# Reordering of the projection stage: the shared feed-forward moves ahead of the remaining Q/K chunks and the V projection, on all engines

A Trainium2 kernel in raw Bass, reviewed for correctness before it was run.

## The reference

~~~python
import numpy as np
import jax
import jax.numpy as jnp
def _softmax(x, axis=-1):
    return jax.nn.softmax(x, axis=axis)
def _gelu(x):
    return jax.nn.gelu(x, approximate=True)
def _silu(x):
    return jax.nn.silu(x)
def _sigmoid(x):
    return jax.nn.sigmoid(x)
def _layernorm(x, axis=-1, eps=1e-05):
    m = jnp.mean(x, axis=axis, keepdims=True)
    v = jnp.var(x, axis=axis, keepdims=True)
    return (x - m) / jnp.sqrt(v + eps)
def _scatter_add(tgt, idx, src, axis=0):
    return tgt.at[idx].add(src)
def _segment_sum(src, seg, n):
    return jax.ops.segment_sum(src, seg, n)
kernel_name = 'mk_prb_d1_jaxref_r4_c44b06'
def setup_inputs(seed: int=0):
    np.random.seed(seed)
    _w = jnp.asarray
    def _L0_attn_setup():
        import jax, jax.numpy as jnp
        import numpy as np
        B, T, D = (4, 512, 256)
        H, Dh = (16, 64)
        key = jax.random.key(seed)
        ks = jax.random.split(key, 5)
        std_qkv = float(np.sqrt(2.0 / (Dh * D)))
        std_o = float(np.sqrt(2.0 / (D * Dh)))
        return {'x': jax.random.normal(ks[0], (B, T, D), dtype=jnp.float32), 'W_Q': jax.random.normal(ks[1], (H, Dh, D), dtype=jnp.float32) * std_qkv, 'b_Q': jnp.zeros((H, Dh), dtype=jnp.float32), 'W_K': jax.random.normal(ks[2], (H, Dh, D), dtype=jnp.float32) * std_qkv, 'b_K': jnp.zeros((H, Dh), dtype=jnp.float32), 'W_V': jax.random.normal(ks[3], (H, Dh, D), dtype=jnp.float32) * std_qkv, 'b_V': jnp.zeros((H, Dh), dtype=jnp.float32), 'W_O': jax.random.normal(ks[4], (H, D, Dh), dtype=jnp.float32) * std_o, 'b_O': jnp.zeros((D,), dtype=jnp.float32)}
    _L0_attn_in = _L0_attn_setup()
    def _L0_ffn_setup():
        import jax, jax.numpy as jnp
        import numpy as np
        E, K, H, I, SI = (32, 8, 256, 128, 512)
        CAP = 512
        LIMIT = 7.0
        SCALE = 2.5
        B, S = (2, 512)
        key = jax.random.key(seed)
        ks = jax.random.split(key, 8)
        s = 0.02
        return {'hidden_states': jax.random.normal(ks[0], (B, S, H), jnp.float32), 'router_weight': jax.random.normal(ks[1], (E, H), jnp.float32) * s, 'e_score_correction_bias': jnp.zeros((E,), jnp.float32), 'gate_up_proj': jax.random.normal(ks[2], (E, 2 * I, H), jnp.float32) * s, 'down_proj': jax.random.normal(ks[3], (E, H, I), jnp.float32) * s, 'shared_gate': jax.random.normal(ks[4], (SI, H), jnp.float32) * s, 'shared_up': jax.random.normal(ks[5], (SI, H), jnp.float32) * s, 'shared_down': jax.random.normal(ks[6], (H, SI), jnp.float32) * s}
    _L0_ffn_in = _L0_ffn_setup()
    _d = {'L0_attn_x': _L0_attn_in['x'], 'L0_attn_W_Q': _L0_attn_in['W_Q'], 'L0_attn_b_Q': _L0_attn_in['b_Q'], 'L0_attn_W_K': _L0_attn_in['W_K'], 'L0_attn_b_K': _L0_attn_in['b_K'], 'L0_attn_W_V': _L0_attn_in['W_V'], 'L0_attn_b_V': _L0_attn_in['b_V'], 'L0_attn_W_O': _L0_attn_in['W_O'], 'L0_attn_b_O': _L0_attn_in['b_O'], 'L0_ffn_router_weight': _L0_ffn_in['router_weight'], 'L0_ffn_e_score_correction_bias': _L0_ffn_in['e_score_correction_bias'], 'L0_ffn_gate_up_proj': _L0_ffn_in['gate_up_proj'], 'L0_ffn_down_proj': _L0_ffn_in['down_proj'], 'L0_ffn_shared_gate': _L0_ffn_in['shared_gate'], 'L0_ffn_shared_up': _L0_ffn_in['shared_up'], 'L0_ffn_shared_down': _L0_ffn_in['shared_down']}
    _x0 = _d['L0_attn_x']
    _d['L0_attn_x'] = jax.random.normal(jax.random.fold_in(jax.random.key(seed), 1), (2, 2048, 256), dtype=_x0.dtype)
    del _x0
    return _d
def reference(L0_attn_x, L0_attn_W_Q, L0_attn_b_Q, L0_attn_W_K, L0_attn_b_K, L0_attn_W_V, L0_attn_b_V, L0_attn_W_O, L0_attn_b_O, L0_ffn_router_weight, L0_ffn_e_score_correction_bias, L0_ffn_gate_up_proj, L0_ffn_down_proj, L0_ffn_shared_gate, L0_ffn_shared_up, L0_ffn_shared_down):
    def _L0_attn_ref(x, W_Q, b_Q, W_K, b_K, W_V, b_V, W_O, b_O):
        import jax, jax.numpy as jnp
        import numpy as np
        B, T, D = (4, 512, 256)
        H, Dh = (16, 64)
        Q = jnp.einsum('btd,hkd->bthk', x, W_Q) + b_Q
        K = jnp.einsum('btd,hkd->bthk', x, W_K) + b_K
        V = jnp.einsum('btd,hkd->bthk', x, W_V) + b_V
        d_head = W_Q.shape[1]
        scores = jnp.einsum('bqhk,bshk->bhqs', Q, K) / jnp.sqrt(jnp.asarray(d_head, x.dtype))
        attn = jax.nn.softmax(scores, axis=-1)
        out_h = jnp.einsum('bhqs,bshk->bqhk', attn, V)
        return jnp.einsum('bqhk,hdk->bqd', out_h, W_O) + b_O
    def _L0_ffn_ref(hidden_states, router_weight, e_score_correction_bias, gate_up_proj, down_proj, shared_gate, shared_up, shared_down):
        import jax, jax.numpy as jnp
        import numpy as np
        E, K, H, I, SI = (32, 8, 256, 128, 512)
        CAP = 512
        LIMIT = 7.0
        SCALE = 2.5
        B, S = (2, 512)
        b, s, _ = hidden_states.shape
        T = b * s
        x = hidden_states.reshape(T, H)
        logits = x.astype(jnp.float32) @ router_weight.astype(jnp.float32).T
        scores = jax.nn.sigmoid(logits)
        _, idx = jax.lax.top_k(scores + e_score_correction_bias, K)
        w = jnp.take_along_axis(scores, idx, axis=1)
        w = w / (w.sum(-1, keepdims=True) + 1e-20) * SCALE
        e_flat = idx.reshape(-1)
        onehot = jax.nn.one_hot(e_flat, E, dtype=jnp.int32)
        pos = jnp.cumsum(onehot, axis=0) - onehot
        pos = jnp.take_along_axis(pos, e_flat[:, None], axis=1)[:, 0]
        keep = pos < CAP
        slot = jnp.where(keep, e_flat * CAP + pos, E * CAP)
        tok = jnp.arange(T * K) // K
        buf = jnp.zeros((E * CAP + 1, H), x.dtype).at[slot].set(x[tok])
        xe = buf[:E * CAP].reshape(E, CAP, H)
        gu = jnp.einsum('ech,eoh->eco', xe, gate_up_proj)
        g, u = (gu[..., :I], gu[..., I:])
        g = jnp.minimum(g, LIMIT)
        u = jnp.clip(u, -LIMIT, LIMIT)
        h = jax.nn.silu(g) * u
        ye = jnp.einsum('eci,ehi->ech', h, down_proj)
        yp = ye.reshape(E * CAP, H)[jnp.minimum(slot, E * CAP - 1)]
        yp = jnp.where(keep[:, None], yp, 0.0) * w.reshape(-1)[:, None]
        routed = jax.ops.segment_sum(yp, tok, num_segments=T).reshape(b, s, H)
        shared = jax.nn.silu(hidden_states @ shared_gate.T) * (hidden_states @ shared_up.T) @ shared_down.T
        return routed + shared
    x = L0_attn_x
    xn = _layernorm(x, axis=-1)
    x = x + _L0_attn_ref(xn, L0_attn_W_Q, L0_attn_b_Q, L0_attn_W_K, L0_attn_b_K, L0_attn_W_V, L0_attn_b_V, L0_attn_W_O, L0_attn_b_O) + _L0_ffn_ref(xn, L0_ffn_router_weight, L0_ffn_e_score_correction_bias, L0_ffn_gate_up_proj, L0_ffn_down_proj, L0_ffn_shared_gate, L0_ffn_shared_up, L0_ffn_shared_down)
    return x
_drawn_inputs = setup_inputs
def setup_inputs(seed=0):
    import zlib
    import numpy as np
    out = dict(_drawn_inputs(seed))
    spreads = {'L0_attn_b_Q': (0.0, 2.0),
     'L0_attn_b_K': (0.0, 2.0),
     'L0_attn_b_V': (0.0, 2.0),
     'L0_attn_b_O': (0.0, 1.339),
     'L0_ffn_e_score_correction_bias': (0.0, 0.8)}
    factors = {'L0_attn_W_Q': 42.611,
     'L0_attn_W_K': 34.998,
     'L0_attn_W_V': 36.1,
     'L0_ffn_router_weight': 8.0,
     'L0_ffn_gate_up_proj': 8.0,
     'L0_ffn_down_proj': 8.0,
     'L0_ffn_shared_gate': 8.0,
     'L0_ffn_shared_up': 8.0,
     'L0_ffn_shared_down': 8.0}
    for name, (base, spread) in spreads.items():
        noise = np.random.default_rng([zlib.crc32(name.encode()), seed]).standard_normal(out[name].shape)
        drawn = base * np.exp(spread * noise) if base else spread * noise
        out[name] = jnp.asarray(drawn.astype(out[name].dtype))
    for name, factor in factors.items():
        out[name] = (out[name] * factor).astype(out[name].dtype)
    return out
~~~

## The kernel before

This version passed the check below.

Parts that the change does not touch are left out, as marked.

~~~python
from contextlib import ExitStack
import concourse.bass as bass
from concourse import mybir
F32 = mybir.dt.float32
F32R = mybir.dt.float32r
BF16 = mybir.dt.bfloat16
U32 = mybir.dt.uint32
ALU = mybir.AluOpType
ACT = mybir.ActivationFunctionType
AX = mybir.AxisListType
P = 128
B, T, D = 2, 2048, 256
TOK = B * T
NT = TOK // P
DK = D // P
H, DH = 16, 64
E, K = 32, 8
I, SI = 128, 512
CAP = 512
LIMIT, SCALE, EPS = 7.0, 2.5, 1e-5
CH = 512
NC = TOK // CH
TPC = CH // P
NS = T // P
SLOTS = E * CAP
# ... lines 26 to 34 left out
class Memory:
    def __init__(self, nc, stack, tag):
        self.nc, self.stack, self.tag = nc, stack, tag
    def sb(self, name, shape, dt=F32):
        return self.stack.enter_context(self.nc.sbuf_tensor(f"{self.tag}_{name}", shape, dt))
    def ps(self, name, shape, dt=F32):
        return self.stack.enter_context(self.nc.psum_tensor(f"{self.tag}_{name}", shape, dt))
    def sem(self, name):
        return self.stack.enter_context(self.nc.semaphore(f"{self.tag}_{name}"))
    def sems(self, name, n):
        return [self.sem(f"{name}{i}") for i in range(n)]
def project_and_route(nc, io, scr, keep):
    with ExitStack() as stack:
# ... lines 48 to 128 left out
        base_stored = m.sem("base_stored")
        sp_waits, pool_waits = m.sem("sp_waits"), m.sem("pool_waits")
        block = stack.enter_context(nc.Block())
        XG = NT // 4
        ZR = SLOTS // P // 4
        N_WEIGHTS = 11
        ROUTED = 2
        COUNTS_AT = 7
# ... lines 137 to 140 left out
        def _(sp):
            sp.dma_start(wr[:, :, :], io["wr"]).then_inc(wr_loaded, 16)
            for g in range(4):
                sp.dma_start(x_sb[:, g * XG:(g + 1) * XG, :],
                             io["x"][g * XG * P:(g + 1) * XG * P, :].rearrange("(t p) d -> p t d", p=P)
                             ).then_inc(x_loaded[g], 16)
            for dst, src in ((wq, io["wq"]), (wk, io["wk"]), (wv, io["wv"]), (wg, io["wg"]),
                             (wu, io["wu"]), (wd, io["wd"])):
                sp.dma_start(dst[:, :, :], src).then_inc(weights_loaded, 16)
            sp.dma_start(bq[:, :], io["bq"]).then_inc(weights_loaded, 16)
            sp.dma_start(bk[:, :], io["bk"]).then_inc(weights_loaded, 16)
            sp.dma_start(bv[:, :], io["bv"].partition_broadcast(P)).then_inc(weights_loaded, 16)
            sp.dma_start(bo[:, :], io["bo"].partition_broadcast(P)).then_inc(weights_loaded, 16)
            sp.dma_start(eb[:, :], io["eb"].partition_broadcast(P)).then_inc(weights_loaded, 16)
            sp.wait_ge(zero_made, 1)
            for g in range(ZR):
                sp.dma_start(scr["xbuf"].rearrange("(g p r) d -> g p (r d)", p=P, r=4)[g], zeros[:, :]
                             ).then_inc(zero_stored, 16)
            sp.dma_start(scr["ye"][SLOTS:SLOTS + P, :], zeros[:, 0:D]).then_inc(zero_stored, 16)
            def store_qk(c):
                for n, u, is_key, pair in qk_units(c):
                    dst = scr["k" if is_key else "q"]
                    wait_apart(sp, qk_lo, n + 1, sp_waits)
                    for part, src in ((0, part_hi), (1, part_lo)):
                        sp.dma_start(dst[part, pair * P:(pair + 1) * P, bass.ds(c * CH, CH)],
                                     src[:, u % 4, :].bitcast(F32)).then_inc(qk_stored[u % 4], 16)
            with sp.Fori(0, NC) as c:
                store_qk(c)
            for t in range(NT):
                for half in range(2):
                    n = 2 * t + half
                    wait_apart(sp, v_lo, n + 1, sp_waits)
                    sp.dma_start(scr["v"][half * 8:half * 8 + 8, :, t, :].rearrange("h p c -> p h c"),
                                 v_parts[:, half, :, :, :].rearrange("p h a c -> p h (a c)").bitcast(F32)
                                 ).then_inc(v_stored[half], 16)
            with sp.Fori(0, NC) as c:
                wait_apart(sp, base_done, c + 1, sp_waits)
                sp.dma_start(scr["base"][:, bass.ds(c * TPC, TPC), :], base[:, :, :]).then_inc(base_stored, 16)
            for n in range(4):
                sp.wait_ge(qk_stored[n], NC * H // 4 * 32)
            for half in range(2):
                sp.wait_ge(v_stored[half], NT * 16)
            sp.wait_ge(base_stored, NC * 16)
            sp.wait_ge(zero_stored, (ZR + 1) * 16)
        @block.gpsimd
        def _(pool):
            ident, n = keep["ident"], 0
            nc.gpsimd.memset(ident[:, :], 0.0)
            nc.gpsimd.memset(earlier[:, :], 1.0)
            nc.gpsimd.memset(onesb[:, :], 1.0)
            nc.gpsimd.memset(minus_half[:, :], -0.5).then_inc(pool_step, 1)
            pool.wait_ge(pool_step, 1)
            nc.gpsimd.affine_select(out=ident[:, :], in_=ident[:, :], compare_op=ALU.not_equal, fill=1.0,
                                    base=0, pattern=[[-1, P]], channel_multiplier=1)
            nc.gpsimd.affine_select(out=earlier[:, :], in_=earlier[:, :], compare_op=ALU.is_gt, fill=0.0,
                                    base=0, pattern=[[1, P]], channel_multiplier=-1)
            nc.gpsimd.iota(ebase[:, :, :], pattern=[[0, NT], [CAP, E]], base=1, channel_multiplier=0,
                           allow_small_or_imprecise_dtypes=True).then_inc(consts_made, 1)
            for g in range(4):
                tiles = slice(g * XG, (g + 1) * XG)
                wait_apart(pool, moments_done, g + 1, pool_waits)
                nc.gpsimd.tensor_scalar(veps[:, tiles], moments[:, tiles, 1], EPS, None, ALU.add
                                        ).then_inc(pool_step, 1)
                wait_apart(pool, pool_step, g + 2, pool_waits)
                nc.gpsimd.tensor_tensor(rstd[:, tiles], veps[:, tiles], minus_half[:, tiles], ALU.pow
                                        ).then_inc(rstd_done, 1)
            for c in range(ROUTED):
                for n, u, is_key, pair in qk_units(c):
                    pool.wait_ge(qk_sum, n + 1)
                    nc.gpsimd.tensor_tensor(part_lo[:, u % 4, :], v_sum[:, u % 2, :],
                                            part_hi[:, u % 4, :].bitcast(F32), ALU.subtract).then_inc(qk_lo, 1)
            pool.wait_ge(index_done, 1)
            pool.wait_ge(zero_stored, (ZR + 1) * 16)
            def scatter(i):
                for q in range(2):
# ... lines 216 to 221 left out
                    for k in range(K):
                        nc.gpsimd.indirect_dma_start(
                            out=scr["xbuf"][:, :],
                            out_offset=bass.IndirectOffsetOnAxis(ap=stage_i[:, q, k:k + 1], axis=0),
                            in_=stage_x[:, q, :], in_offset=None,
                            bounds_check=SLOTS - 1, oob_is_err=False).then_inc(scattered[q], 16)
            scatter(0)
            with pool.Fori(1, NT // 2) as i:
                scatter(i)
            for q in range(2):
                pool.wait_ge(scattered[q], NT // 2 * K * 16)
        @block.scalar
        def _(act):
            for n in range(2 * NC):
                act.wait_ge(xt_ready, n + 1)
                nc.scalar.copy(xnT[:, n % 2, (n // 2) * CH:(n // 2 + 1) * CH], ps[:, n % 4, :]
                               ).then_inc(xnT_done, 1)
            for half in range(2):
                act.wait_ge(logits_done, half + 1)
                nc.scalar.activation(score[:, half * 16:half * 16 + 16, :],
                                     ps[:, 4 + half, :].rearrange("p (t e) -> p t e", e=E), ACT.Sigmoid
                                     ).then_inc(score_done, 1)
            def qk_high(c):
                for n, u, is_key, pair in qk_units(c):
                    bias = (bk if is_key else bq)[:, pair:pair + 1]
                    act.wait_ge(qk_ready, n + 1)
                    wait_pos(act, qk_stored[u % 4], (c * 4 + u // 4) * 32)
                    nc.scalar.activation(part_hi[:, u % 4, :], ps[:, 4 + u % 4, :], ACT.Identity, bias=bias
                                         ).then_inc(qk_hi, 1)
                    if isinstance(c, int):
                        wait_pos(act, qk_lo, n - 1)
                        nc.scalar.activation(v_sum[:, u % 2, :], ps[:, 4 + u % 4, :], ACT.Identity, bias=bias
                                             ).then_inc(qk_sum, 1)
            for c in range(ROUTED):
                qk_high(c)
            with act.Fori(ROUTED, NC) as c:
                qk_high(c)
            for n in range(2 * NT):
                act.wait_ge(v_summed, n + 1)
                wait_pos(act, v_stored[n % 2], (n // 2) * 16)
                nc.scalar.copy(v_parts[:, n % 2, :, 0, :],
                               v_sum[:, n % 2, :].rearrange("p (h c) -> p h c", c=DH)).then_inc(v_hi, 1)
            with act.Fori(0, NC) as c:
                for u in range(4):
                    act.wait_ge(gu_ready, c * 4 + u + 1)
                    nc.scalar.activation(silu_g[:, u % 2, :], ps[:, 2 * (u % 2), :], ACT.Silu
                                         ).then_inc(silu_done, 1)
        @block.vector
        def _(dve):
            nc.vector.memset(zeros[:, :], 0.0).then_inc(zero_made, 1)
            for g in range(4):
                tiles = range(g * XG, (g + 1) * XG)
                dve.wait_ge(x_loaded[g], 16)
                for t in tiles:
                    last = nc.vector.bn_stats(stats[:, t, :], x_sb[:, t, :])
                last.then_inc(stats_done, 1)
                dve.wait_ge(stats_done, g + 1)
                for t in tiles:
                    last = nc.vector.bn_aggr(moments[:, t, :], stats[:, t, :])
                last.then_inc(moments_done, 1)
                dve.wait_ge(moments_done, g + 1)
                dve.wait_ge(rstd_done, g + 1)
                for t in tiles:
                    last = nc.vector.tensor_scalar(xn[:, t, :], x_sb[:, t, :], moments[:, t, 0:1],
                                                   rstd[:, t:t + 1], ALU.subtract, ALU.mult)
                    if t % TPC == TPC - 1:
                        last.then_inc(xn_done, 1)
            steps = [0]
# ... lines 290 to 295 left out
            link(nc.vector.tensor_tensor(key[:, :, :], score[:, :, :],
                                         eb[:, :].unsqueeze(1).to_broadcast([P, NT, E]), ALU.add))
            for t in range(NT):
                last = nc.vector.max(top[:, t, :], key[:, t, :])
# ... lines 300 to 310 left out
            link(nc.vector.tensor_tensor(weight[:, :, :], weight[:, :, :],
                                         wsum[:, :].unsqueeze(2).to_broadcast([P, NT, E]), ALU.mult))
            nc.vector.tensor_scalar(weight[:, :, :], weight[:, :, :], SCALE, None, ALU.mult)
            dve.wait_ge(counts_done, 1)
            counts = ps[:, 2:4, :].rearrange("p b (t e) -> p (b t) e", e=E)
# ... lines 316 to 318 left out
            for s in (1, 2, 4, 8, 16):
                nc.vector.tensor_copy(b[:, 0:s, :], a[:, 0:s, :])
                link(nc.vector.tensor_tensor(b[:, s:NT, :], a[:, s:NT, :], a[:, 0:NT - s, :], ALU.add))
                a, b = b, a
            link(nc.vector.tensor_tensor(b[:, :, :], counts, a[:, :, :], ALU.subtract))
            nc.vector.tensor_tensor(a[:, :, :], within, b[:, :, :], ALU.subtract).then_inc(counts_read, 1)
            dve.wait_ge(counts_read, 1)
            link(nc.vector.scalar_tensor_tensor(out=b[:, :, :], in0=a[:, :, :], scalar=float(CAP),
                                                in1=mask[:, :, :], op0=ALU.is_lt, op1=ALU.mult))
            dve.wait_ge(consts_made, 1)
            link(nc.vector.tensor_tensor(a[:, :, :], a[:, :, :], ebase[:, :, :], ALU.add))
            link(nc.vector.tensor_tensor(key[:, :, :], a[:, :, :], b[:, :, :], ALU.mult))
            for t in range(NT):
                last = nc.vector.max(top[:, t, :], key[:, t, :])
            link(last)
            rows = ta[:, 0:K, :].rearrange("p k e -> p (k e)")
            flat = top[:, :, :].rearrange("p t k -> p (t k)")
            link(nc.vector.tensor_scalar(rows, flat, 0.0, float(SLOTS + 1), ALU.is_equal, ALU.mult))
            nc.vector.scalar_tensor_tensor(out=keep["index"][:, :, :].rearrange("p t k -> p (t k)"), in0=rows,
                                           scalar=-1.0, in1=flat, op0=ALU.add, op1=ALU.add
                                           ).then_inc(index_done, 1)
            dve.wait_ge(index_done, 1)
            for k in range(K):
                link(nc.vector.tensor_tensor(ta[:, :, :], key[:, :, :],
                                             top[:, :, k:k + 1].to_broadcast([P, NT, E]), ALU.is_equal))
                link(nc.vector.tensor_tensor(tb[:, :, :], ta[:, :, :], weight[:, :, :], ALU.mult))
                nc.vector.tensor_reduce(keep["gain"][:, :, k:k + 1], tb[:, :, :], AX.X, ALU.add)
            link(nc.vector.tensor_tensor(x_sb[:, :, :], x_sb[:, :, :],
                                         bo[:, :].unsqueeze(1).to_broadcast([P, NT, D]), ALU.add))
            dve.wait_ge(qk_lo, ROUTED * H)
            with dve.Fori(ROUTED, NC) as c:
                for n, u, is_key, pair in qk_units(c):
                    bias = (bk if is_key else bq)[:, pair:pair + 1]
                    dve.wait_ge(qk_hi, n + 1)
                    nc.vector.scalar_tensor_tensor(out=part_lo[:, u % 4, :], in0=ps[:, 4 + u % 4, :], scalar=bias,
                                                   in1=part_hi[:, u % 4, :].bitcast(F32), op0=ALU.add,
                                                   op1=ALU.subtract).then_inc(qk_lo, 1)
            def v_low(n):
                dve.wait_ge(v_hi, n + 1)
                nc.vector.tensor_tensor(v_parts[:, n % 2, :, 1, :],
                                        v_sum[:, n % 2, :].rearrange("p (h c) -> p h c", c=DH),
                                        v_parts[:, n % 2, :, 0, :].bitcast(F32), ALU.subtract).then_inc(v_lo, 1)
            for n in range(2 * NT):
                dve.wait_ge(v_ready, n + 1)
                wait_pos(dve, v_lo, n - 1)
                nc.vector.tensor_tensor(v_sum[:, n % 2, :], ps[:, n % 4, :],
                                        bv[:, (n % 2) * 512:(n % 2 + 1) * 512], ALU.add).then_inc(v_summed, 1)
                if n:
                    v_low(n - 1)
            v_low(2 * NT - 1)
            def shared(c):
                for u in range(4):
                    dve.wait_ge(silu_done, c * 4 + u + 1)
                    if u == 0:
                        wait_pos(dve, down_ready, c)
                    nc.vector.tensor_tensor(hid[:, u, :], silu_g[:, u % 2, :], ps[:, 2 * (u % 2) + 1, :],
                                            ALU.mult).then_inc(hid_done, 1)
                dve.wait_ge(down_ready, c + 1)
                wait_pos(dve, base_stored, c * 16)
                for h in range(2):
                    last = nc.vector.tensor_tensor(base[:, 2 * h:2 * h + 2, :],
                                                   ps[:, 4 + h, :].rearrange("p (t d) -> p t d", d=D),
                                                   x_sb[:, bass.ds(c * TPC + 2 * h, 2), :], ALU.add)
                last.then_inc(base_done, 1)
            shared(0)
            with dve.Fori(1, NC) as c:
                shared(c)
        @block.tensor
        def _(pe):
            def logits(c):
                pe.wait_ge(xnT_done, 2 * c + 2)
                for t in range(c * TPC, (c + 1) * TPC):
                    out = ps[:, 4 + t // 16, (t % 16) * E:(t % 16 + 1) * E]
                    for k in range(DK):
                        last = nc.tensor.matmul(out, xnT[:, k, t * P:(t + 1) * P], wr[:, k, :],
                                                start=(k == 0), stop=(k == DK - 1))
                    if t % 16 == 15:
                        last.then_inc(logits_done, 1)
            pe.wait_ge(consts_made, 1)
            for c in range(NC):
                pe.wait_ge(xn_done, c + 1)
                for k in range(DK):
                    n = 2 * c + k
                    wait_pos(pe, xnT_done, n - 3)
                    for j in range(TPC):
                        last = nc.tensor.transpose(ps[:, n % 4, j * P:(j + 1) * P],
                                                   xn[:, c * TPC + j, k * P:(k + 1) * P], keep["ident"][:, :])
                    last.then_inc(xt_ready, 1)
                if c == 0:
                    pe.wait_ge(wr_loaded, 16)
                if c:
                    logits(c - 1)
            logits(NC - 1)
            def counts():
                pe.wait_ge(mask_done, 1)
                for h in range(2):
                    nc.tensor.matmul(ps[:, h, :], earlier[:, :], maskb[:, h * 512:(h + 1) * 512],
                                     start=True, stop=True)
                    last = nc.tensor.matmul(ps[:, 2 + h, :], onesb[:, :], maskb[:, h * 512:(h + 1) * 512],
                                            start=True, stop=True)
                last.then_inc(counts_done, 1)
            pe.wait_ge(weights_loaded, N_WEIGHTS * 16)
            pe.wait_ge(score_done, 2)
            def qk(c):
                for n, u, is_key, pair in qk_units(c):
                    w = wk if is_key else wq
                    wait_pos(pe, qk_lo, n - 3)
                    for k in range(DK):
                        last = nc.tensor.matmul(ps[:, 4 + u % 4, :], w[:, k, pair * P:(pair + 1) * P],
                                                xnT[:, k, bass.ds(c * CH, CH)],
                                                start=(k == 0), stop=(k == DK - 1))
                    last.then_inc(qk_ready, 1)
                    if isinstance(c, int) and u == COUNTS_AT:
                        counts()
            qk(0)
            with pe.Fori(1, NC) as c:
                qk(c)
            pe.wait_ge(counts_read, 1)
            for n in range(2 * NT):
                t, half = n // 2, n % 2
                wait_pos(pe, v_summed, n - 3)
                for k in range(DK):
                    last = nc.tensor.matmul(ps[:, n % 4, :], xnT[:, k, t * P:(t + 1) * P],
                                            wv[:, k, half * 512:(half + 1) * 512],
                                            start=(k == 0), stop=(k == DK - 1))
                last.then_inc(v_ready, 1)
            def gate_up(c, u):
                wait_pos(pe, hid_done, c * 4 + u - 1)
                for bank, w in ((2 * (u % 2), wg), (2 * (u % 2) + 1, wu)):
                    for k in range(DK):
                        last = nc.tensor.matmul(ps[:, bank, :], w[:, k, u * P:(u + 1) * P],
                                                xnT[:, k, bass.ds(c * CH, CH)],
                                                start=(k == 0), stop=(k == DK - 1))
                last.then_inc(gu_ready, 1)
            def shared(c, following):
                for u in range(1, 4):
                    gate_up(c, u)
                if following:
                    gate_up(c + 1, 0)
                pe.wait_ge(hid_done, c * 4 + 4)
                wait_pos(pe, base_done, c)
                for j in range(TPC):
                    for u in range(4):
                        last = nc.tensor.matmul(ps[:, 4 + j // 2, (j % 2) * D:(j % 2 + 1) * D],
                                                hid[:, u, j * P:(j + 1) * P], wd[:, u, :],
                                                start=(u == 0), stop=(u == 3))
                last.then_inc(down_ready, 1)
            pe.wait_ge(v_summed, 2 * NT)
            pe.wait_ge(qk_lo, NC * H)
            gate_up(0, 0)
            shared(0, True)
            with pe.Fori(1, NC - 1) as c:
                shared(c, True)
            shared(NC - 1, False)
def run_experts(nc, io, scr, keep):
    with ExitStack() as stack:
        m = Memory(nc, stack, "ex")
        ps = m.ps("ps", [P, 8, CH])
        CT = CAP // P
        xe = m.sb("xe", [P, 2, CT, D])
        xeT = m.sb("xeT", [P, 2, DK, CAP])
        gu = m.sb("gu", [P, 2, DK, 2 * I])
        dn = m.sb("dn", [P, 2, D])
        gate = m.sb("gate", [P, 2, CAP])
        up = m.sb("up", [P, 2, CAP])
        silu_g = m.sb("silu_g", [P, 2, CAP])
        hid = m.sb("hid", [P, 2, CAP])
        dn_old = m.sb("dn_old", [P, 2, D])
        ye = m.sb("ye", [P, 2, CT, D])
        loaded = m.sems("loaded", 2)
        turned = m.sem("turned")
        xeT_done = m.sem("xeT_done")
        gu_ready = m.sem("gu_ready")
        gate_done = m.sem("gate_done")
        up_done = m.sem("up_done")
        silu_done = m.sem("silu_done")
        hid_done = m.sem("hid_done")
        dn_kept = m.sem("dn_kept")
        down_ready = m.sem("down_ready")
        ye_done = m.sem("ye_done")
        stored = m.sems("stored", 2)
        sp_waits, pool_waits = m.sem("sp_waits"), m.sem("pool_waits")
        block = stack.enter_context(nc.Block())
        @block.sync
        def _(sp):
            def load(i):
                for q in range(2):
                    e = 2 * i + q
                    wait_apart(sp, turned, 2 * i + q - 1, sp_waits)
                    wait_apart(sp, gu_ready, 2 * i + q - 1, sp_waits)
                    wait_apart(sp, dn_kept, 2 * i + q - 1, sp_waits)
                    sp.dma_start(xe[:, q, :, :], scr["xbuf"][bass.ds(e * CAP, CAP), :]
                                 .rearrange("(t p) d -> p t d", p=P)).then_inc(loaded[q], 16)
# ... lines 512 to 530 left out
        @block.scalar
        def _(act):
            def turn(i, q):
                n = 2 * i + q
                act.wait_ge(turned, n + 1)
                nc.scalar.copy(xeT[:, q, :, :], ps[:, 0:2, :]).then_inc(xeT_done, 1)
            def down(i, q):
                n = 2 * i + q
                act.wait_ge(down_ready, n + 1)
                wait_pos(act, stored[q], i * 16)
                nc.scalar.copy(ye[:, q, :, :].rearrange("p t d -> p (t d)"),
                               ps[:, 2:4, :].rearrange("p b c -> p (b c)")).then_inc(ye_done, 1)
            def silu(i, q):
                n = 2 * i + q
                act.wait_ge(gate_done, n + 1)
                nc.scalar.activation(silu_g[:, q, :], gate[:, q, :], ACT.Silu).then_inc(silu_done, 1)
            for q in range(2):
                turn(0, q)
# ... lines 549 to 560 left out
        def _(dve):
            def hidden(i):
                for q in range(2):
                    n = 2 * i + q
                    dve.wait_ge(gu_ready, n + 1)
                    wait_pos(dve, down_ready, n - 1)
                    nc.vector.tensor_copy(dn_old[:, q, :], dn[:, q, :]).then_inc(dn_kept, 1)
                    nc.vector.tensor_scalar(gate[:, q, :], ps[:, 4 + 2 * q, :], LIMIT, None, ALU.min
# ... lines 569 to 571 left out
                    dve.wait_ge(up_done, n + 1)
                    dve.wait_ge(silu_done, n + 1)
                    nc.vector.tensor_tensor(hid[:, q, :], silu_g[:, q, :], up[:, q, :], ALU.mult
                                            ).then_inc(hid_done, 1)
            hidden(0)
            with dve.Fori(1, E // 2) as i:
                hidden(i)
        @block.tensor
        def _(pe):
# ... lines 581 to 588 left out
            def gate_up(i, q):
# ... lines 590 to 592 left out
                for side in range(2):
                    for k in range(DK):
                        last = nc.tensor.matmul(ps[:, 4 + 2 * q + side, :], gu[:, q, k, side * I:(side + 1) * I],
                                                xeT[:, q, k, :], start=(k == 0), stop=(k == DK - 1))
                last.then_inc(gu_ready, 1)
            def down(i, q):
                n = 2 * i + q
                pe.wait_ge(hid_done, n + 1)
                pe.wait_ge(dn_kept, n + 1)
                wait_pos(pe, ye_done, n)
                for t in range(CT):
                    last = nc.tensor.matmul(ps[:, 2 + t // 2, (t % 2) * D:(t % 2 + 1) * D],
                                            hid[:, q, t * P:(t + 1) * P], dn_old[:, q, :], start=True, stop=True)
                last.then_inc(down_ready, 1)
            for q in range(2):
                turn(0, q)
# ... lines 609 to 619 left out
GT = 4
TILES = T // P
GROUPS = TILES // GT
PV_LAG = GT + 1
OUT_LAG = 2 * GT + 1
LAST = OUT_LAG + TILES
BANK = (4, 5, 7, 7)
FREED = (4, 4, 3, 1)
OUT_BANK = 4
BACK = (1, 1, 1, 2)
def attend(nc, io, scr, keep):
    with ExitStack() as stack:
        m = Memory(nc, stack, "at")
# ... lines 633 to 680 left out
        g_stored = m.sem("g_stored")
        sp_waits, pool_waits = m.sem("sp_waits"), m.sem("pool_waits")
        block = stack.enter_context(nc.Block())
        def slots(b, h):
# ... lines 685 to 710 left out
        def _(sp):
            def load_q(b, h, g):
                group = (b * H + h) * GROUPS + g
                wait_apart(sp, scored, 2 * GT * (group - 1), sp_waits)
                for part, dst in ((0, q_hh), (1, q_ll)):
                    src = scr["q"][part, bass.ds(h * DH, DH), b * T + g * CH:b * T + (g + 1) * CH]
                    for rows_ in (slice(0, DH), slice(DH, P)):
                        sp.dma_start(dst[rows_, g % 2, :].bitcast(F32), src).then_inc(q_loaded[g % 2], 16)
            def load_k(b, h, side):
                head = b * H + h
                wait_apart(sp, scored, 2 * ((head - 1) * TILES + (side + 1) * TILES // 2), sp_waits)
                for part in range(2):
                    sp.dma_start(k_hl[part * DH:(part + 1) * DH, side, :].bitcast(F32),
                                 scr["k"][part, bass.ds(h * DH, DH), b * T:(b + 1) * T]).then_inc(k_loaded[side], 16)
            def load_v(b, h, quarter):
                wait_apart(sp, pv_done, GT * ((b * H + h) * GROUPS - 1) + quarter + 1, sp_waits)
                tiles = slice(quarter * GT, (quarter + 1) * GT)
                sp.dma_start(v_hl[:, tiles, :].bitcast(F32),
                             scr["v"][bass.ds(h, 1), :, b * NS + quarter * GT:b * NS + (quarter + 1) * GT, :]
                             .rearrange("a p t c -> p (a t) c")).then_inc(v_loaded[quarter], 16)
            def load_wo(b, h, side):
                wait_apart(sp, projected, (b * H + h) * TILES - TILES // 2 * (1 - side), sp_waits)
                sp.dma_start(wo[:, side, :], io["wo"][bass.ds(h, 1), :, :].rearrange("a p d -> p (a d)")
                             ).then_inc(wo_loaded[side], 16)
# ... lines 735 to 759 left out
        def _(pool):
# ... lines 761 to 765 left out
            with pool.Fori(0, NT) as n:
# ... lines 767 to 773 left out
                for r in range(2):
# ... lines 775 to 779 left out
                    for k in range(4):
                        nc.gpsimd.tensor_scalar(rows[:, k, :], rows[:, k, :], g_gain[:, 4 * r + k:4 * r + k + 1],
                                                None, ALU.mult).then_inc(g_step, 1)
                        wait_apart(pool, g_step, n * (2 * K) + 8 * r + 2 * k + 1, pool_waits)
                        nc.gpsimd.tensor_tensor(rest[:, :], rest[:, :], rows[:, k, :], ALU.add).then_inc(g_step, 1)
                        wait_apart(pool, g_step, n * (2 * K) + 8 * r + 2 * k + 2, pool_waits)
                pool.dma_start(scr["rest"][:, bass.ds(n, 1), :].rearrange("p a d -> p (a d)"), rest[:, :]
                               ).then_inc(g_stored, 16)
                wait_apart(pool, g_stored, n * 16 + 16, pool_waits)
            for t in range(2):
                pool.dma_start(rest_t[:, t, :], scr["rest"][:, t, :]).then_inc(rest_loaded[t], 16)
            for t in range(TILES):
                pool.wait_ge(finished, t + 1)
                pool.dma_start(io["out"][t * P:(t + 1) * P, :], acc[:, t, :]).then_inc(stored, 16)
                if t + 2 < TILES:
                    pool.dma_start(rest_t[:, t % 2, :], scr["rest"][:, t + 2, :]).then_inc(rest_loaded[t % 2], 16)
                pool.wait_ge(stored, 16 * (t + 1))
                pool.dma_start(acc[:, t, :], scr["rest"][:, TILES + t, :]).then_inc(restarted, 16)
        @block.tensor
        def _(pe):
            def transpose(s, unit):
# ... lines 801 to 810 left out
                last.then_inc(turned, 1)
            def score(s, half):
                i, head = s["s"], s["head"]
                g, j, side = i // GT, i % GT, i // (TILES // 2)
                if half == 0 and j == 0:
                    pe.wait_ge(q_loaded[g % 2], 64 * (head * 2 + g // 2) + 64)
                if half == 0 and i % (TILES // 2) == 0:
                    pe.wait_ge(k_loaded[side], 32 * head + 32)
                wait_pos(pe, exp_done, 2 * s["tile"] - 1 + half)
                for c in (2 * half, 2 * half + 1):
                    for q, first in ((q_hh, True), (q_ll, False)):
# ... lines 822 to 868 left out
        @block.scalar
        def _(act):
            def high(s, unit):
                i = s["s"] - BACK[unit]
                n = (s["tile"] - BACK[unit]) * GT + unit
                act.wait_ge(turned, n + 1)
                nc.scalar.copy(pT_hi[:, i // GT % 2, unit * GT:(unit + 1) * GT, i % GT * P:(i % GT + 1) * P],
                               ps[:, BANK[unit], :].rearrange("p (t c) -> p t c", c=P)).then_inc(high_done, 1)
            def exponent(s, half):
                i, tile = s["s"], s["tile"]
                if half == 0:
                    act.wait_ge(max_done, tile + 1)
                wait_pos(act, turned, GT * (tile - 2) + 2 * half + 2)
                nc.scalar.activation(prob[:, i % 2, half * 1024:(half + 1) * 1024],
                                     ps[:, 2 * half:2 * half + 2, :].rearrange("p b c -> p (b c)"),
                                     ACT.Exp, bias=neg_max[:, i % 2:i % 2 + 1], scale=DH ** -0.5,
                                     accum_out=half_sum[:, i % TILES, half:half + 1]).then_inc(exp_done, 1)
            def body(b, h, s):
                if s["late"]:
# ... lines 888 to 894 left out
                if s["pv"] and s["pv"][2] == GT - 1:
                    group, parity, _ = s["pv"]
                    act.wait_ge(pv_done, GT * (group + 1))
                    wait_pos(act, projected, GT * (group - 1))
                    nc.scalar.copy(oT[:, parity, :], ps[:, 6, :]).then_inc(oT_done, 1)
            over_heads(act, body)
        @block.vector
        def _(dve):
            def low(s, unit):
# ... lines 904 to 907 left out
                nc.vector.tensor_tensor(pT_lo[where], ps[:, BANK[unit], :].rearrange("p (t c) -> p t c", c=P),
                                        pT_hi[where].bitcast(F32), ALU.subtract).then_inc(low_done, 1)
            def maximum(s, half):
                i, tile = s["s"], s["tile"]
                dve.wait_ge(scored, 2 * tile + half + 1)
                nc.vector.tensor_reduce(half_max[:, i % 2, half:half + 1], ps[:, 2 * half:2 * half + 2, :],
                                        AX.XY, ALU.max).then_inc(max_step, 1)
# ... lines 915 to 963 left out
def build(nc, io):
    scr = {
        "xbuf": nc.dram_tensor("xbuf", (SLOTS, D), F32, kind="Internal").ap(),
        "ye": nc.dram_tensor("ye", (SLOTS + P, D), F32, kind="Internal").ap(),
        "q": nc.dram_tensor("q_parts", (2, H * DH, TOK), F32, kind="Internal").ap(),
        "k": nc.dram_tensor("k_parts", (2, H * DH, TOK), F32, kind="Internal").ap(),
        "v": nc.dram_tensor("v_parts", (H, P, NT, P), F32, kind="Internal").ap(),
        "base": nc.dram_tensor("base", (P, NT, D), F32, kind="Internal").ap(),
        "rest": nc.dram_tensor("rest", (P, NT, D), F32, kind="Internal").ap(),
# ... lines 973 to 983 left out
def kernel(**inputs):
# ... lines 985 to 1012 left out
    for name, v in laid.items():
        v = np.ascontiguousarray(v)
        arrays[f"in_{name}"] = v
        io[name] = nc.dram_tensor(f"in_{name}", v.shape, mybir.dt.from_np(v.dtype), kind="ExternalInput").ap()
    io["out"] = nc.dram_tensor("out", (TOK, D), F32, kind="ExternalOutput").ap()
# ... lines 1018 to 1021 left out
~~~

## The change

While GpSimd is busy scattering routed tokens, the other engines should do work that does not need it. The change finishes the two Q/K chunks whose low parts GpSimd computes (`ROUTED = 2`), then runs the shared gate/up/down feed-forward, then the remaining Q/K chunks and V. The loops on the sync, scalar, vector and tensor queues are reordered together so every queue meets the phases in the same order. Waits at the phase borders (`qk_lo` at `ROUTED * H`, `base_done` at `NC`) protect the PSUM banks that the phases share.

~~~diff
--- before.py
+++ after.py
@@ -163,20 +163,22 @@
                     wait_apart(sp, qk_lo, n + 1, sp_waits)
                     for part, src in ((0, part_hi), (1, part_lo)):
                         sp.dma_start(dst[part, pair * P:(pair + 1) * P, bass.ds(c * CH, CH)],
                                      src[:, u % 4, :].bitcast(F32)).then_inc(qk_stored[u % 4], 16)
+            for c in range(ROUTED):
+                store_qk(c)
             with sp.Fori(0, NC) as c:
+                wait_apart(sp, base_done, c + 1, sp_waits)
+                sp.dma_start(scr["base"][:, bass.ds(c * TPC, TPC), :], base[:, :, :]).then_inc(base_stored, 16)
+            with sp.Fori(ROUTED, NC) as c:
                 store_qk(c)
             for t in range(NT):
                 for half in range(2):
                     n = 2 * t + half
                     wait_apart(sp, v_lo, n + 1, sp_waits)
                     sp.dma_start(scr["v"][half * 8:half * 8 + 8, :, t, :].rearrange("h p c -> p h c"),
                                  v_parts[:, half, :, :, :].rearrange("p h a c -> p h (a c)").bitcast(F32)
                                  ).then_inc(v_stored[half], 16)
-            with sp.Fori(0, NC) as c:
-                wait_apart(sp, base_done, c + 1, sp_waits)
-                sp.dma_start(scr["base"][:, bass.ds(c * TPC, TPC), :], base[:, :, :]).then_inc(base_stored, 16)
             for n in range(4):
                 sp.wait_ge(qk_stored[n], NC * H // 4 * 32)
             for half in range(2):
                 sp.wait_ge(v_stored[half], NT * 16)
@@ -253,20 +255,20 @@
                         nc.scalar.activation(v_sum[:, u % 2, :], ps[:, 4 + u % 4, :], ACT.Identity, bias=bias
                                              ).then_inc(qk_sum, 1)
             for c in range(ROUTED):
                 qk_high(c)
+            with act.Fori(0, NC) as c:
+                for u in range(4):
+                    act.wait_ge(gu_ready, c * 4 + u + 1)
+                    nc.scalar.activation(silu_g[:, u % 2, :], ps[:, 2 * (u % 2), :], ACT.Silu
+                                         ).then_inc(silu_done, 1)
             with act.Fori(ROUTED, NC) as c:
                 qk_high(c)
             for n in range(2 * NT):
                 act.wait_ge(v_summed, n + 1)
                 wait_pos(act, v_stored[n % 2], (n // 2) * 16)
                 nc.scalar.copy(v_parts[:, n % 2, :, 0, :],
                                v_sum[:, n % 2, :].rearrange("p (h c) -> p h c", c=DH)).then_inc(v_hi, 1)
-            with act.Fori(0, NC) as c:
-                for u in range(4):
-                    act.wait_ge(gu_ready, c * 4 + u + 1)
-                    nc.scalar.activation(silu_g[:, u % 2, :], ps[:, 2 * (u % 2), :], ACT.Silu
-                                         ).then_inc(silu_done, 1)
         @block.vector
         def _(dve):
             nc.vector.memset(zeros[:, :], 0.0).then_inc(zero_made, 1)
             for g in range(4):
@@ -344,8 +346,25 @@
                 link(nc.vector.tensor_tensor(tb[:, :, :], ta[:, :, :], weight[:, :, :], ALU.mult))
                 nc.vector.tensor_reduce(keep["gain"][:, :, k:k + 1], tb[:, :, :], AX.X, ALU.add)
             link(nc.vector.tensor_tensor(x_sb[:, :, :], x_sb[:, :, :],
                                          bo[:, :].unsqueeze(1).to_broadcast([P, NT, D]), ALU.add))
+            def shared(c):
+                for u in range(4):
+                    dve.wait_ge(silu_done, c * 4 + u + 1)
+                    if u == 0:
+                        wait_pos(dve, down_ready, c)
+                    nc.vector.tensor_tensor(hid[:, u, :], silu_g[:, u % 2, :], ps[:, 2 * (u % 2) + 1, :],
+                                            ALU.mult).then_inc(hid_done, 1)
+                dve.wait_ge(down_ready, c + 1)
+                wait_pos(dve, base_stored, c * 16)
+                for h in range(2):
+                    last = nc.vector.tensor_tensor(base[:, 2 * h:2 * h + 2, :],
+                                                   ps[:, 4 + h, :].rearrange("p (t d) -> p t d", d=D),
+                                                   x_sb[:, bass.ds(c * TPC + 2 * h, 2), :], ALU.add)
+                last.then_inc(base_done, 1)
+            shared(0)
+            with dve.Fori(1, NC) as c:
+                shared(c)
             dve.wait_ge(qk_lo, ROUTED * H)
             with dve.Fori(ROUTED, NC) as c:
                 for n, u, is_key, pair in qk_units(c):
                     bias = (bk if is_key else bq)[:, pair:pair + 1]
@@ -365,25 +384,8 @@
                                         bv[:, (n % 2) * 512:(n % 2 + 1) * 512], ALU.add).then_inc(v_summed, 1)
                 if n:
                     v_low(n - 1)
             v_low(2 * NT - 1)
-            def shared(c):
-                for u in range(4):
-                    dve.wait_ge(silu_done, c * 4 + u + 1)
-                    if u == 0:
-                        wait_pos(dve, down_ready, c)
-                    nc.vector.tensor_tensor(hid[:, u, :], silu_g[:, u % 2, :], ps[:, 2 * (u % 2) + 1, :],
-                                            ALU.mult).then_inc(hid_done, 1)
-                dve.wait_ge(down_ready, c + 1)
-                wait_pos(dve, base_stored, c * 16)
-                for h in range(2):
-                    last = nc.vector.tensor_tensor(base[:, 2 * h:2 * h + 2, :],
-                                                   ps[:, 4 + h, :].rearrange("p (t d) -> p t d", d=D),
-                                                   x_sb[:, bass.ds(c * TPC + 2 * h, 2), :], ALU.add)
-                last.then_inc(base_done, 1)
-            shared(0)
-            with dve.Fori(1, NC) as c:
-                shared(c)
         @block.tensor
         def _(pe):
             def logits(c):
                 pe.wait_ge(xnT_done, 2 * c + 2)
@@ -429,20 +431,8 @@
                                                 start=(k == 0), stop=(k == DK - 1))
                     last.then_inc(qk_ready, 1)
                     if isinstance(c, int) and u == COUNTS_AT:
                         counts()
-            qk(0)
-            with pe.Fori(1, NC) as c:
-                qk(c)
-            pe.wait_ge(counts_read, 1)
-            for n in range(2 * NT):
-                t, half = n // 2, n % 2
-                wait_pos(pe, v_summed, n - 3)
-                for k in range(DK):
-                    last = nc.tensor.matmul(ps[:, n % 4, :], xnT[:, k, t * P:(t + 1) * P],
-                                            wv[:, k, half * 512:(half + 1) * 512],
-                                            start=(k == 0), stop=(k == DK - 1))
-                last.then_inc(v_ready, 1)
             def gate_up(c, u):
                 wait_pos(pe, hid_done, c * 4 + u - 1)
                 for bank, w in ((2 * (u % 2), wg), (2 * (u % 2) + 1, wu)):
                     for k in range(DK):
@@ -462,15 +452,28 @@
                         last = nc.tensor.matmul(ps[:, 4 + j // 2, (j % 2) * D:(j % 2 + 1) * D],
                                                 hid[:, u, j * P:(j + 1) * P], wd[:, u, :],
                                                 start=(u == 0), stop=(u == 3))
                 last.then_inc(down_ready, 1)
-            pe.wait_ge(v_summed, 2 * NT)
-            pe.wait_ge(qk_lo, NC * H)
+            for c in range(ROUTED):
+                qk(c)
+            pe.wait_ge(counts_read, 1)
+            pe.wait_ge(qk_lo, ROUTED * H)
             gate_up(0, 0)
             shared(0, True)
             with pe.Fori(1, NC - 1) as c:
                 shared(c, True)
             shared(NC - 1, False)
+            pe.wait_ge(base_done, NC)
+            with pe.Fori(ROUTED, NC) as c:
+                qk(c)
+            for n in range(2 * NT):
+                t, half = n // 2, n % 2
+                wait_pos(pe, v_summed, n - 3)
+                for k in range(DK):
+                    last = nc.tensor.matmul(ps[:, n % 4, :], xnT[:, k, t * P:(t + 1) * P],
+                                            wv[:, k, half * 512:(half + 1) * 512],
+                                            start=(k == 0), stop=(k == DK - 1))
+                last.then_inc(v_ready, 1)
 def run_experts(nc, io, scr, keep):
     with ExitStack() as stack:
         m = Memory(nc, stack, "ex")
         ps = m.ps("ps", [P, 8, CH])
~~~

## The check

The check is the build for the chip, then a run in the instruction-level simulator with its race detector on. The run must end, and the outputs must be finite and agree with the reference within bounds. The ways it can end:

A. it passes
B. a data race: two accesses to the same memory (SBUF, PSUM or DRAM) that nothing orders, a PSUM bank conflict among them
C. a semaphore race: a wait that different increments can meet, or an increment or clear that is not ordered with a wait and can change what the wait sees
D. deadlock or hang: instructions wait on each other for ever, whether the build finds the cycle, the simulator stops, or the run times out
E. NaN or inf turns up in an output or on the way
F. wrong values: finite, but they differ from the reference by more than the check allows
G. a read of memory that was never written or still holds another tile's data, or an access out of bounds
H. the build refuses the kernel: no space, an operand or instruction that the hardware rules do not allow, or a check of the builder such as low-precision accumulation
I. the chip stops the program with an error

## The review, before the run

**PSUM banks 0–3 around the routing counts (least trusted).** `counts()` is issued from inside `qk` under `if isinstance(c, int) and u == COUNTS_AT`.
- Before, only `qk(0)` had a Python integer; chunks 1 to 7 ran in `pe.Fori(1, NC)`. So `counts()` was emitted once.
- Now `for c in range(ROUTED): qk(c)` passes the integers 0 and 1. Each chunk has 16 units, so `u == 7` occurs at n = 7 and at n = 23. `counts()` is emitted twice.
- The second copy again writes `ps[:, h, :]` and `ps[:, 2 + h, :]`, which are banks 0 to 3 on all partitions.

The reader of those banks is VectorE. After `dve.wait_ge(counts_done, 1)` it does the five-step scan, then reads `counts` (banks 2–3) and `within`, and only then raises `counts_read`. The first `counts()` satisfies its wait.

What could hold the second copy back until VectorE has read?
- Its own wait is `pe.wait_ge(mask_done, 1)`, already true.
- Unit 23 waits for `qk_lo` at 20. For c < ROUTED that increment comes from GpSimd, which waits on `qk_sum` from ScalarE.
- ScalarE waits on `qk_ready` (TensorE), `qk_stored` (SP) and `qk_lo` (GpSimd).
- None of these passes through VectorE after `counts_done`.
- `pe.wait_ge(counts_read, 1)` stands after both chunks, so it protects `gate_up(0, 0)` but not the second `counts()`.

TensorE's second write and VectorE's reads are therefore unordered. The operands `earlier`, `onesb` and `maskb` are the same, so a complete rewrite stores equal numbers. That does not order the accesses. The Trainium skill's PSUM page also makes a TensorE write against a VectorE read in one bank and quadrant a collision, whatever the data.

**`counts_done`.** It now reaches 2 and the only visible wait is for 1. Both increments come from TensorE in order, so the wait is not ambiguous.

**Banks 4–7, Q/K to shared and back.** `pe.wait_ge(qk_lo, ROUTED * H)` means 32 units are finished, and each follows both ScalarE reads through `qk_sum`. The down matmuls use banks 4–5, and `pe.wait_ge(base_done, NC)` covers VectorE's last read before chunk 2. Safe.

**Banks 0–3, shared to V.** Every down phase waits `hid_done` at `c * 4 + 4`. Each hidden product follows its SiLU, so both readers are finished before V. Safe.

**`silu_g`, `hid`, `base`.** `gate_up` waits `hid_done` at `c * 4 + u - 1`, which frees the two-slot `silu_g`. `hid` is rewritten only after `down_ready` at c. `base` waits `base_stored` at `c * 16`. These are the former conditions, moved whole.

**`part_hi`, `part_lo`, `v_sum`.** SP stores chunks 0 and 1 before the base loop, then stores from `ROUTED`. ScalarE's `qk_stored` thresholds still match. VectorE keeps `dve.wait_ge(qk_lo, ROUTED * H)` before taking over `qk_lo` from GpSimd, so the two incrementers stay separated.

**Deadlock.** The phase order agrees: SP does q/k 0–1, base, q/k 2–7, v. ScalarE does high 0–1, SiLU, high 2–7, V copies. VectorE does routing, shared, low 2–7, V. TensorE matches. GpSimd needs `index_done`, which VectorE raises before `shared(0)`. Totals are unchanged: 32 `gu_ready`, 8 `base_done`, 128 `qk_lo`. No cycle found.

**Values and build.** No shape, dtype or arithmetic changes. `x_sb + bo` is linked before `shared(0)` reads it. Static indices already worked for `qk(0)`. Buffer declarations are not all shown, so an alias between routing scratch and `silu_g` or `hid` cannot be excluded.

Chances: A 7%, B 85%, C 3%, D 2%, E 0.5%, F 1%, G 0.5%, H 0.5%, I 0.5%.

Forecast: B

## The result

The version failed with a data race.

~~~text
PsumBankConflict: PSUM bank conflict (core 0): PE WRITE(pr_ps) and the earlier DVE READ(pr_ps) both use PSUM bank 0, partitions 0-31, and nothing orders them: the earlier instruction is DVE instruction #183 and engine PE is only synchronized with DVE instructions through #163. Two engines may not access one 2048-byte PSUM bank within the same 32-partition quadrant at the same time, reads included and whether or not their bytes overlap (here partitions 0-127 on DVE and 0-127 on PE): the bank is one single-ported RAM per partition and the hardware does not arbitrate. On trn2 the NEFF runs to completion and NRT reports TRAINIUM_NC_ERROR_TYPE_PSUM_COLLISION (NRT_EXEC_COMPLETED_WITH_ERR, code 1004), a colliding read can return corrupted data and a colliding Activation or DVE write is mostly dropped; measured for every pairing of a PE write, an Activation read or write and a DVE read or write in one block, clean across quadrants and across banks. Order the two with a semaphore wait, or put them on different banks. (neuron-cc's scheduler fences such pairs, in a pass concourse does not run; Tile serializes the accesses to each PSUM bank.)
Prior Instruction I-1501 : DVE TensorTensor wait:S[pr_route_step]>=16 out=[dt.float32@pr_tables_set+1024:[[2048, 128], [1, 1024]]] in=[dt.float32@pr_ps_set:[[4096, 128], [1, 1024]], dt.float32@pr_tables_set:[[2048, 128], [1, 1024]]] op=AluOpType.subtract  update:S[pr_counts_read]++1
Current Instruction I-2274 :  PE Matmult wait:S[pr_mask_done]>=1 out=[dt.float32@pr_ps_set:[[4096, 128], [1, 512]]] in=[dt.bfloat16@pr_maskb_set:[[1024, 128], [1, 512]], dt.bfloat16@pr_earlier_set:[[128, 128], [1, 128]]] start_tensor_calc=True stop_tensor_calc=True tile_size=(128, 128) tile_position=(0, 0) 
~~~

## The repair

A later version passed the same check. Against the failing version:

~~~diff
--- before.py
+++ after.py
@@ -424,19 +424,19 @@
             def qk(c):
                 for n, u, is_key, pair in qk_units(c):
                     w = wk if is_key else wq
                     wait_pos(pe, qk_lo, n - 3)
                     for k in range(DK):
                         last = nc.tensor.matmul(ps[:, 4 + u % 4, :], w[:, k, pair * P:(pair + 1) * P],
                                                 xnT[:, k, bass.ds(c * CH, CH)],
                                                 start=(k == 0), stop=(k == DK - 1))
                     last.then_inc(qk_ready, 1)
-                    if isinstance(c, int) and u == COUNTS_AT:
+                    if isinstance(c, int) and n == COUNTS_AT:
                         counts()
             def gate_up(c, u):
                 wait_pos(pe, hid_done, c * 4 + u - 1)
                 for bank, w in ((2 * (u % 2), wg), (2 * (u % 2) + 1, wu)):
                     for k in range(DK):
                         last = nc.tensor.matmul(ps[:, bank, :], w[:, k, u * P:(u + 1) * P],
                                                 xnT[:, k, bass.ds(c * CH, CH)],
                                                 start=(k == 0), stop=(k == DK - 1))
                 last.then_inc(gu_ready, 1)
~~~

## Why

**The cause.** `counts()` is emitted from inside `qk` under `if isinstance(c, int) and u == COUNTS_AT`, with `COUNTS_AT = 7`. That guard does not say "once". It says "once in every chunk whose index is a Python integer".

Before the change only `qk(0)` passed such an integer, because chunks 1 to 7 ran inside `pe.Fori(1, NC)`. The change replaces this with `for c in range(ROUTED): qk(c)`, and `ROUTED` is 2. Chunks 0 and 1 both satisfy the guard, so the four counting matmuls are emitted at n = 7 and again at n = 23.

**Matching the message.**
- The prior instruction is a VectorE subtract that reads 1024 floats at the start of `pr_ps` and increments `counts_read`. That is `nc.vector.tensor_tensor(a[:, :, :], within, b[:, :, :], ALU.subtract).then_inc(counts_read, 1)`, which reads banks 0 and 1.
- The current instruction is a matmul of `earlier` and the first 512 columns of `maskb` into bank 0, waiting on `mask_done` at 1. That is the first matmul of a `counts()` call, with h = 0.

It must be the second call. The VectorE read stands after `dve.wait_ge(counts_done, 1)`, and only the end of a `counts()` call raises that semaphore. The first call therefore finishes before the read and cannot come after it.

**Why nothing orders them.** The second call's own wait, `mask_done` at 1, was already met for the first. Just before it, unit 23 waits for `qk_lo` at 20. For chunks below `ROUTED` GpSimd raises `qk_lo` after `qk_sum` from ScalarE, and ScalarE follows `qk_ready` from TensorE, `qk_stored` from SP and `qk_lo` itself. No link in that chain comes from VectorE after the counts were read.

The wait that names this read, `pe.wait_ge(counts_read, 1)`, stands after both chunks in TensorE's code. This agrees with the tool's figures: TensorE knows VectorE only through #163, while the read is #183.

**The repair.** The single changed line tests `n == COUNTS_AT` instead of `u == COUNTS_AT`. The index n runs on across chunks, as `qk_ready` at n + 1 and the final `NC * H` show, so n = 7 occurs only in chunk 0. The second `counts()` disappears, and with it the conflicting write. The remaining call is the one that `counts_done` guards, and `pe.wait_ge(counts_read, 1)` still protects banks 0 to 3 before `gate_up(0, 0)`.

This cures the fault: the surplus instructions are gone, and the check is not bypassed. The `isinstance` test still keeps the call out of the runtime loop. The reordering of the phases is untouched by the repair, and the repaired version passed with it in place.

**Not settled.** The report shown names one conflict. Whether it would also have reported the second call's writes to banks 1 to 3 was not run. Which VectorE instruction #163 is cannot be read from the printed code; the one that raises `mask_done` would fit. Placing a `counts_read` wait before the second call would order that pair but keep redundant work; not run.

## On a chip

It can do harm on a chip: by the Trainium skill's PSUM page, a TensorE write that meets a VectorE read in one bank and quadrant raises a collision error (the run completes with status 1004) and mostly corrupts the read, even though this rewrite would store the same counts. From the code, a corrupted `within` would flow into the slot indices of the routed tokens. Nothing shown tells whether the two would actually overlap in time on hardware.

## The review in hindsight

The forecast was right, and for the cause that the tool reported. The deciding step was to ask for which values of `c` the guard holds: "Now `for c in range(ROUTED): qk(c)` passes the integers 0 and 1", hence a second `counts()` at n = 23.

The review then did not stop at the duplicate. It asked what could hold the second call back, followed `qk_lo` through GpSimd, ScalarE and SP, and found that `pe.wait_ge(counts_read, 1)` comes too late. It also rejected the argument that writing equal numbers makes the rewrite harmless. The tool's report names one of the reads it listed, that of `within` in banks 0 and 1. No real flaw shows in the steps that led to the forecast.

## What to carry to other kernels

When a loop is split or peeled differently, look for guards inside the body that test whether the index is static. Such a guard fires once for every peeled trip, so work meant to happen once should be tied to a global index. For any write that is thereby repeated, find every reader of the first copy, on each engine, and check that its completion is waited on before the second copy. Rewriting equal values gives no order, and a PSUM bank and quadrant shared by TensorE and VectorE needs one whatever the data.
